# A change to a kernel

A Trainium2 kernel in Tile for eight cores. Each change is traced through the code before it is run; then its result is given, and at the end why.

## The inputs

From the reference program:

~~~python
kernel_name = 'mk_xattn_ffn_d1_seqx_r8_8c8be4'
~~~

The reference program's inputs, by name, type and shape, before any split over the cores:

~~~text
x: bfloat16 [4, 256, 256]
ctx_2048: bfloat16 [4, 256, 256]
mask_Bx1xS2_ff0: bfloat16 [4, 1, 256]
L0_ffn_gate_w: bfloat16 [16, 256]
L0_ffn_w1: bfloat16 [16, 176, 256]
L0_ffn_w2: bfloat16 [16, 256, 176]
L0_ffn_w3: bfloat16 [16, 176, 256]
L0_ffn_sw1: bfloat16 [352, 256]
L0_ffn_sw2: bfloat16 [256, 352]
L0_ffn_sw3: bfloat16 [352, 256]
~~~

## The kernel

This version passes the check below.

~~~python
import concourse.bass as bass
from concourse import mybir
from concourse.libnrt import PhysicalAddress, get_dma_mask_from_physical, logical_to_physical_core_id
from concourse.masks import make_identity
F32 = mybir.dt.float32
BF16 = mybir.dt.bfloat16
I16 = mybir.dt.int16
ALU = mybir.AluOpType
ACTF = mybir.ActivationFunctionType
AX = mybir.AxisListType
ENG = mybir.EngineType
ALL8 = ("core_a", "core_b", "hbm")
INTER = 176
UNIT = 352
NU = 9
SH = 8
def input_shard_spec():
    return {
        "x": (("core_a", "core_b"), "hbm", None),
        "ctx_2048": (("core_a", "core_b"), None, None),
        "mask_Bx1xS2_ff0": (("core_a", "core_b"), None, None),
        "L0_ffn_w1": (ALL8, None, None),
        "L0_ffn_w2": (ALL8, None, None),
        "L0_ffn_w3": (ALL8, None, None),
    }
def kernel(tc, ins, outs):
    nc = tc.nc
    x, ctx, mask = ins["x"], ins["ctx_2048"], ins["mask_Bx1xS2_ff0"]
    out = outs[0]
    groups = [list(range(8))]
    V, S, G, T = nc.vector, nc.scalar, nc.gpsimd, nc.tensor
    with tc.sbuf_pool(name="cst", bufs=1) as cp, tc.sbuf_pool(name="wk", bufs=3) as wk, \
            tc.psum_pool(name="ps", bufs=5) as pp, tc.psum_pool(name="ph", bufs=2) as ph, \
            tc.psum_pool(name="py", bufs=1) as py, \
            tc.manual_schedule(engines={ENG.PE, ENG.Activation, ENG.DVE, ENG.Pool, ENG.SP}):
        def ct(shape, dt, name):
            return cp.tile(shape, dt, name=name)
        def ps(shape, dt, name):
            return pp.tile(shape, dt, name=name, tag="ps")
        def pt(shape, dt, name):
            return ph.tile(shape, dt, name=name, tag="ph")
        x_sb = ct([128, 256], BF16, "x_sb")
        c_sb = ct([128, 2, 256], BF16, "c_sb")
        mk = ct([128, 256], BF16, "mk")
        gw = ct([16, 256], BF16, "gw")
        nat = {}
        def load_up(nm, w):
            t = ct([88, 4, 256], BF16, nm + "n")
            nc.sync.dma_start(out=t[:], in_=w.rearrange("(c p) d -> p c d", p=88))
            nat[nm] = t
        nc.scalar.dma_start(out=x_sb[:], in_=x.rearrange("b s d -> (b s) d"))
        nc.sync.dma_start(out=c_sb[:], in_=ctx.rearrange("b (h p) n -> p (b h) n", p=128))
        S.preload_act_table(ACTF.Silu)
        load_up("w1", ins["L0_ffn_w1"].rearrange("e i d -> (e i) d"))
        load_up("w3", ins["L0_ffn_w3"].rearrange("e i d -> (e i) d"))
        t = ct([128, 2, 2, INTER], BF16, "w2n")
        for e in range(2):
            nc.sync.dma_start(out=t[:, :, e, :], in_=ins["L0_ffn_w2"][e, :, :].rearrange("(h p) i -> p h i", p=128))
        nat["w2"] = t
        nc.sync.dma_start(out=gw[:], in_=ins["L0_ffn_gate_w"][:, :])
        nc.sync.dma_start(out=mk[:], in_=mask[0, 0:1, :].broadcast_to([128, 256]))
        load_up("sw1", ins["L0_ffn_sw1"])
        load_up("sw3", ins["L0_ffn_sw3"])
        t = ct([128, 2, UNIT], BF16, "sw2n")
        nc.sync.dma_start(out=t[:], in_=ins["L0_ffn_sw2"].rearrange("(h p) i -> p h i", p=128))
        nat["sw2"] = t
        idf = ct([128, 128], F32, "idf")
        idb = ct([128, 128], BF16, "idb")
        one = ct([1, 128], F32, "one")
        mhalf = ct([128, 1], F32, "mhalf")
        am = ct([1, 2], F32, "am")
        ama = ct([1, 8, 2], F32, "ama")
        W1 = ct([128, NU, 2, UNIT], BF16, "W1")
        W3 = ct([128, NU, 2, UNIT], BF16, "W3")
        W2 = ct([128, NU, 3, 256], BF16, "W2")
        my1 = ct([128, 2, UNIT], BF16, "my1")
        my3 = ct([128, 2, UNIT], BF16, "my3")
        my2 = ct([128, 3, 256], BF16, "my2")
        fin = ct([128, 256], BF16, "fin")
        every = ct([128, 8, 256], BF16, "every")
        h_all = ct([128, NU, 384], BF16, "h_all")
        s_all = ct([128, NU, UNIT], BF16, "s_all")
        V.memset(every[:], 0.0)
        with tc.collective(replica_groups=groups, shared_outs=[ama[:], W1[:, 0:8], W3[:, 0:8], W2[:, 0:8], every[:]], sems=5) as cc:
            s_am, s_w1, s_w3, s_w2, s_out = cc.sems
            make_identity(nc, idf[:])
            make_identity(nc, idb[:])
            V.memset(one[:], 1.0 / 448.0)
            V.memset(mhalf[:], -0.5)
            V.memset(my2[96:128, 2, :], 0.0)
            V.memset(W2[96:128, SH, 2, :], 0.0)
            G.memset(h_all[:, :, UNIT:384], 0.0)
            def up_t(nm):
                p = ps([128, 2, UNIT], BF16, "wt")
                for k in range(2):
                    for c in range(4):
                        T.transpose(p[:, k, c * 88:(c + 1) * 88], nat[nm][:, c, k * 128:(k + 1) * 128], idb[0:88, 0:88])
                return p
            def down_t(src):
                p = ps([128, 3, 256], BF16, "wt")
                for c, n in ((0, 128), (1, 128), (2, 96)):
                    for hh in range(2):
                        T.transpose(p[0:n, c, hh * 128:(hh + 1) * 128], src[:, hh, c * 128:c * 128 + n], idb[:])
                return p
            def down_e(dst, p, e1):
                e1(dst[:, 0:2, :], p[:, 0:2, :])
                e1(dst[0:96, 2, :], p[0:96, 2, :])
            def share(dst, src, sem):
                cc.remote_dma_broadcast_einops(dst[:, 0:8].rearrange("p r k i -> p r (k i)"), src[:].rearrange("p k i -> p (k i)"),
                                               remote_sem=sem, repeat="R p f -> S p R f")
            st = ct([128, 6], F32, "st")
            mv = ct([128, 2], F32, "mv")
            ve = ct([128, 1], F32, "ve")
            rstd = ct([128, 1], F32, "rstd")
            xc = ct([128, 256], F32, "xc")
            xn = ct([128, 256], F32, "xn")
            rm = ct([128, 1], F32, "rm")
            pm = ct([128, 2], F32, "pm")
            amc = ct([1, 1], F32, "amc")
            V.bn_stats(st[:], x_sb[:])
            V.bn_aggr(mv[:], st[:])
            V.tensor_scalar(ve[:], mv[:, 1:2], 1e-5, None, ALU.add)
            G.tensor_tensor(rstd[:], ve[:], mhalf[:], ALU.pow)
            V.tensor_scalar(xc[:], x_sb[:], mv[:, 0:1], None, ALU.subtract)
            V.tensor_reduce(pm[:, 1:2], c_sb[:], AX.XY, ALU.max, apply_absolute_value=True)
            V.tensor_reduce(rm[:], xc[:], AX.X, ALU.max, apply_absolute_value=True)
            V.tensor_scalar(pm[:, 0:1], rm[:], rstd[:], 1e-12, ALU.mult, ALU.max)
            p1 = up_t("w1")
            pc = ps([1, 128], F32, "pc")
            T.transpose(pc[:], pm[:, 1:2], idf[:])
            px = pt([1, 128], F32, "px")
            T.transpose(px[:], pm[:, 0:1], idf[:])
            V.tensor_reduce(amc[:], pc[:], AX.X, ALU.max)
            V.tensor_reduce(am[:, 0:1], px[:], AX.X, ALU.max)
            V.tensor_scalar(am[:, 1:2], amc[:], 1e-12, None, ALU.max)
            S.mul(xn[:], xc[:], rstd[:])
            S.copy(my1[:], p1[:])
            cc.remote_dma_broadcast_einops(ama[:], am[:], remote_sem=s_am, repeat="R p f -> S p R f")
            share(W1, my1, s_w1)
            xnT = py.tile([128, 256], F32, name="xnT", tag="py")
            for k in range(2):
                T.transpose(xnT[:, k * 128:(k + 1) * 128], xn[:, k * 128:(k + 1) * 128], idf[:])
            xnS = ct([128, 256], F32, "xnS")
            S.copy(xnS[:], xnT[:])
            p3 = up_t("w3")
            V.tensor_copy(my3[:], p3[:])
            share(W3, my3, s_w3)
            gwf = ct([16, 256], F32, "gwf")
            xm = ct([128, 256], F32, "xm")
            G.tensor_copy(gwf[:], gw[:])
            G.tensor_tensor(xm[:], x_sb[:], mk[:], ALU.add)
            cc.wait_inc(s_am, 16, acquire=[ama[:]])
            amp = pt([128, 8, 2], F32, "amp")
            T.matmul(amp[:].rearrange("p r c -> p (r c)"), one[:], ama[:].rearrange("p r c -> p (r c)"), start=True, stop=True)
            amx = ct([128, 2], F32, "amx")
            sc = ct([128, 2], F32, "sc")
            inv = ct([128, 1], F32, "inv")
            V.tensor_reduce(amx[:], amp[:].rearrange("p r c -> p c r"), AX.X, ALU.max)
            V.reciprocal(sc[:], amx[:])
            qx = ct([128, 256], BF16, "qx")
            qc = ct([128, 512], BF16, "qc")
            vx, vmx, mx, yx = (ct([128, 256], BF16, n) for n in ("vx", "vmx", "mx", "yx"))
            vc, vmc, mc, yc = (ct([128, 512], BF16, n) for n in ("vc", "vmc", "mc", "yc"))
            xsx = ct([128, 256], F32, "xsx")
            xsc = ct([128, 512], F32, "xsc")
            cf = c_sb[:].rearrange("p h n -> p (h n)")
            h0, h1 = slice(0, 256), slice(256, 512)
            def floor_(vm, v):
                V.tensor_scalar(vm, v, 2.0 ** -6, 16.0, ALU.max, ALU.mult)
            def magic(m, vm):
                V.tensor_scalar(m.bitcast(I16), vm.bitcast(I16), 0x7F80, 0x0040, ALU.bitwise_and, ALU.bitwise_or)
            def add(y, xs, m):
                V.scalar_tensor_tensor(y, xs, -448.0, m, ALU.max, ALU.add)
            S.activation(vx[:], xnS[:], ACTF.Abs, scale=sc[:, 0:1])
            S.activation(vc[:, h1], cf[:, h1], ACTF.Abs, scale=sc[:, 1:2])
            S.activation(vc[:, h0], cf[:, h0], ACTF.Abs, scale=sc[:, 1:2])
            G.tensor_scalar(xsc[:, h1], cf[:, h1], sc[:, 1:2], 448.0, ALU.mult, ALU.min)
            G.tensor_scalar(xsc[:, h0], cf[:, h0], sc[:, 1:2], 448.0, ALU.mult, ALU.min)
            V.tensor_scalar(xsx[:], xnS[:], sc[:, 0:1], 448.0, ALU.mult, ALU.min)
            V.tensor_tensor(inv[:], amx[:, 0:1], amx[:, 1:2], ALU.mult)
            floor_(vmx[:], vx[:])
            magic(mx[:], vmx[:])
            floor_(vmc[:, h1], vc[:, h1])
            add(yx[:], xsx[:], mx[:])
            magic(mc[:, h1], vmc[:, h1])
            floor_(vmc[:, h0], vc[:, h0])
            add(yc[:, h1], xsc[:, h1], mc[:, h1])
            magic(mc[:, h0], vmc[:, h0])
            V.tensor_tensor(qx[:], yx[:], mx[:], ALU.subtract)
            G.tensor_tensor(qc[:, h1], yc[:, h1], mc[:, h1], ALU.subtract)
            add(yc[:, h0], xsc[:, h0], mc[:, h0])
            V.tensor_tensor(qc[:, h0], yc[:, h0], mc[:, h0], ALU.subtract)
            p2 = down_t(nat["w2"][:].rearrange("p h e i -> p h (e i)"))
            down_e(my2, p2, S.copy)
            share(W2, my2, s_w2)
            gwp = pt([128, 2, 16], F32, "gwp")
            for k in range(2):
                T.transpose(gwp[:, k, :], gwf[:, k * 128:(k + 1) * 128], idf[0:16, 0:16])
            gwT = ct([128, 2, 16], F32, "gwT")
            S.mul(gwT[:], gwp[:], 0.5)
            q1 = up_t("sw1")
            S.copy(W1[:, SH], q1[:])
            q3 = up_t("sw3")
            S.copy(W3[:, SH], q3[:])
            q2 = down_t(nat["sw2"])
            warm = pt([128, 512], F32, "warm")
            def busy(n, cols=512):
                for _ in range(n):
                    T.matmul(warm[:, 0:cols], idb[:], cf[:, 0:cols], start=True, stop=True)
            busy(2)
            at = ps([128, 256], F32, "at")
            for k in range(2):
                T.matmul(at[:], qx[:, k * 128:(k + 1) * 128], qc[:, k * 256:(k + 1) * 256], start=k == 0, stop=k == 1)
            x1 = ct([128, 256], F32, "x1")
            rsum = ct([128, 1], F32, "rsum")
            V.scalar_tensor_tensor(x1[:], at[:], inv[:], xm[:], ALU.mult, ALU.add, accum_out=rsum[:])
            busy(2)
            st2 = ct([128, 6], F32, "st2")
            mv2 = ct([128, 2], F32, "mv2")
            ve2 = ct([128, 1], F32, "ve2")
            rs2 = ct([128, 1], F32, "rs2")
            tf = ct([128, 256], F32, "tf")
            V.tensor_scalar(tf[:], x1[:], 256.0, rsum[:], ALU.mult, ALU.subtract)
            V.bn_stats(st2[:], x1[:])
            tpf = pt([128, 2, 128], F32, "tpf")
            for k in range(2):
                T.transpose(tpf[:, k, :], tf[:, k * 128:(k + 1) * 128], idf[:])
            busy(1)
            tT = ct([128, 2, 128], BF16, "tT")
            tTf = ct([128, 2, 128], F32, "tTf")
            S.copy(tT[:], tpf[:])
            V.bn_aggr(mv2[:], st2[:])
            V.tensor_copy(tTf[:], tpf[:])
            V.tensor_scalar(ve2[:], mv2[:, 1:2], 1e-5, 65536.0, ALU.add, ALU.mult)
            G.tensor_tensor(rs2[:], ve2[:], mhalf[:], ALU.pow)
            cc.wait_inc(s_w1, 16, acquire=[W1[:, 0:8]])
            cc.wait_inc(s_w3, 16, acquire=[W3[:, 0:8]])
            cc.wait_inc(s_w2, 16, acquire=[W2[:, 0:8]])
            order = [SH] + list(range(8))
            yp = py.tile([128, 256], F32, name="yp", tag="py")
            hT = {}
            def mm_a(u):
                a = ps([128, UNIT], F32, "a")
                for k in range(2):
                    T.matmul(a[:], tT[:, k, :], W1[:, u, k, :], start=k == 0, stop=k == 1)
                S.activation(s_all[:, u, :], a[:], ACTF.Silu, scale=rs2[:])
            def mm_b(u):
                b = ps([128, UNIT], F32, "b")
                for k in range(2):
                    T.matmul(b[:], tT[:, k, :], W3[:, u, k, :], start=k == 0, stop=k == 1)
                if u == SH:
                    V.scalar_tensor_tensor(h_all[:, u, 0:UNIT], b[:], rs2[:], s_all[:, u, :], ALU.mult, ALU.mult)
                else:
                    for e in range(2):
                        c = slice(e * INTER, (e + 1) * INTER)
                        V.scalar_tensor_tensor(h_all[:, u, c], b[:, c], g[:, 2 * u + e:2 * u + e + 1], s_all[:, u, c], ALU.mult, ALU.mult)
            def tr(u):
                hp = pt([128, 3, 128], BF16, "hp")
                for c in range(3):
                    T.transpose(hp[:, c, :], h_all[:, u, c * 128:(c + 1) * 128], idb[:])
                hT[u] = ct([128, 3, 128], BF16, f"hT{u}")
                S.copy(hT[u][:], hp[:])
            def mm_y(u):
                n = order.index(u)
                for c in range(3):
                    T.matmul(yp[:], hT[u][:, c, :], W2[:, u, c, :], start=n == 0 and c == 0, stop=n == NU - 1 and c == 2)
            m8 = ct([128, 8], F32, "m8")
            d = ct([128, 16], F32, "d")
            th = ct([128, 16], F32, "th")
            den = ct([128, 16], F32, "den")
            ex = ct([128, 16], F32, "ex")
            sm = ct([128, 1], F32, "sm")
            gm = ct([128, 16], F32, "gm")
            g = ct([128, 16], F32, "g")
            mm_a(SH)
            lgp = pt([128, 16], F32, "lgp")
            for k in range(2):
                T.matmul(lgp[:], tTf[:, k, :], gwT[:, k, :], start=k == 0, stop=k == 1)
            V.max(m8[:], lgp[:])
            V.tensor_scalar(d[:], lgp[:], m8[:, 0:1], None, ALU.subtract)
            mm_a(0)
            S.activation(th[:], d[:], ACTF.Tanh, scale=rs2[:])
            mm_a(1)
            V.tensor_scalar(den[:], th[:], -1.0, 1.0, ALU.mult, ALU.add)
            V.reciprocal(den[:], den[:])
            V.scalar_tensor_tensor(ex[:], th[:], 1.0, den[:], ALU.add, ALU.mult, accum_out=sm[:])
            mm_b(SH)
            V.scalar_tensor_tensor(gm[:], lgp[:], m8[:, 1:2], ex[:], ALU.is_ge, ALU.mult)
            V.reciprocal(sm[:], sm[:])
            V.tensor_scalar(g[:], gm[:], sm[:], rs2[:], ALU.mult, ALU.mult)
            mm_a(2)
            mm_b(0)
            down_e(W2[:, SH], q2, S.copy)
            for i in range(1, 8):
                tr(order[i - 1])
                if i + 2 < 8:
                    mm_a(i + 2)
                mm_b(i)
                if i >= 4:
                    mm_y(order[i - 4])
            tr(6)
            mm_y(order[4])
            tr(7)
            for i in range(5, 9):
                mm_y(order[i])
            V.tensor_tensor(fin[:], yp[:], x1[:], ALU.add)
            for arm in tc.SwitchCoreId([ENG.Pool]):
                node, rank = arm.node_id_4, arm.logical % 8
                first = arm.logical - rank
                def phys(r):
                    return logical_to_physical_core_id(first + r, node, trn_type="TRN2")
                to = PhysicalAddress.from_phys(phys(0), node_id=node)
                cc.remote_dma(every[:, rank, :], fin[:], remote_sem=s_out, pid=to.pnc, routing_id=to.rid,
                              dma_engine_mask=get_dma_mask_from_physical(phys(rank), phys(0)))
                if rank == 0:
                    total = sum(get_dma_mask_from_physical(phys(r), phys(0)).bit_count() for r in range(8))
                    cc.wait_inc(s_out, total, acquire=[every[:]])
        nc.sync.dma_start(out=out.rearrange("b s d -> (b s) d").rearrange("(r p) f -> p r f", p=128), in_=every[:])
~~~

## The check

Each version is built for the chip and then run in the instruction-level simulator with its race detector on. The run must end, and the outputs must be finite and agree with the reference within bounds. A version can fail by a data race, a semaphore race, a deadlock, NaN or inf, wrong values, a read of memory that it has not written, or a refusal by the build. The simulator fills memory that was never written with NaN and refuses most reads of bytes that still belong to an earlier tile. Tile gives a tile its slot at its first write; tiles of one tag take their slots in the order in which the code first writes them, while other ready work may be reordered; a deadlock over slots is found when the kernel is built. The race detector takes semaphore waits and drains, with what follows from them, as order. Queue order serves between TensorE's matmuls and transposes, except in the row-tile case below; on another engine it does not order a compute instruction's write after an earlier compute instruction's read, whatever the distance. It also counts as data races, when nothing orders them, two engines on one PSUM bank and 32-partition quadrant, reads included; two matmuls from different row tiles of one tiling mode into one bank and quadrant; and two Pool instructions in which different Q7 cores both read or both write the same 16 partitions, the cores being counted from each operand's start partition. A wait on an engine's compute instruction covers its earlier compute instructions. Most reads of SBUF or PSUM bytes last written under another tensor's name are refused, padding included.

## Change 1, to the kernel above

~~~diff
--- before.py
+++ after.py
@@ -12,8 +12,10 @@
 ALL8 = ("core_a", "core_b", "hbm")
 INTER = 176
 UNIT = 352
+PAD = 384 - UNIT
 NU = 9
 SH = 8
+REST = UNIT - 8 * PAD
 def input_shard_spec():
     return {
         "x": (("core_a", "core_b"), "hbm", None),
@@ -29,7 +31,7 @@
     out = outs[0]
     groups = [list(range(8))]
     V, S, G, T = nc.vector, nc.scalar, nc.gpsimd, nc.tensor
-    with tc.sbuf_pool(name="cst", bufs=1) as cp, tc.sbuf_pool(name="wk", bufs=3) as wk, \
+    with tc.sbuf_pool(name="cst", bufs=1) as cp, \
             tc.psum_pool(name="ps", bufs=5) as pp, tc.psum_pool(name="ph", bufs=2) as ph, \
             tc.psum_pool(name="py", bufs=1) as py, \
             tc.manual_schedule(engines={ENG.PE, ENG.Activation, ENG.DVE, ENG.Pool, ENG.SP}):
@@ -43,33 +45,34 @@
         c_sb = ct([128, 2, 256], BF16, "c_sb")
         mk = ct([128, 256], BF16, "mk")
         gw = ct([16, 256], BF16, "gw")
+        w2n = ct([128, 2, 384], BF16, "w2n")
+        sw2n = ct([128, 2, REST], BF16, "sw2n")
         nat = {}
         def load_up(nm, w):
             t = ct([88, 4, 256], BF16, nm + "n")
             nc.sync.dma_start(out=t[:], in_=w.rearrange("(c p) d -> p c d", p=88))
             nat[nm] = t
-        nc.scalar.dma_start(out=x_sb[:], in_=x.rearrange("b s d -> (b s) d"))
+        nc.sync.dma_start(out=x_sb[:], in_=x.rearrange("b s d -> (b s) d"))
         nc.sync.dma_start(out=c_sb[:], in_=ctx.rearrange("b (h p) n -> p (b h) n", p=128))
         S.preload_act_table(ACTF.Silu)
         load_up("w1", ins["L0_ffn_w1"].rearrange("e i d -> (e i) d"))
         load_up("w3", ins["L0_ffn_w3"].rearrange("e i d -> (e i) d"))
-        t = ct([128, 2, 2, INTER], BF16, "w2n")
-        for e in range(2):
-            nc.sync.dma_start(out=t[:, :, e, :], in_=ins["L0_ffn_w2"][e, :, :].rearrange("(h p) i -> p h i", p=128))
-        nat["w2"] = t
         nc.sync.dma_start(out=gw[:], in_=ins["L0_ffn_gate_w"][:, :])
         nc.sync.dma_start(out=mk[:], in_=mask[0, 0:1, :].broadcast_to([128, 256]))
+        for e in range(2):
+            nc.sync.dma_start(out=w2n[:, :, e * INTER:(e + 1) * INTER], in_=ins["L0_ffn_w2"][e, :, :].rearrange("(h p) i -> p h i", p=128))
         load_up("sw1", ins["L0_ffn_sw1"])
         load_up("sw3", ins["L0_ffn_sw3"])
-        t = ct([128, 2, UNIT], BF16, "sw2n")
-        nc.sync.dma_start(out=t[:], in_=ins["L0_ffn_sw2"].rearrange("(h p) i -> p h i", p=128))
-        nat["sw2"] = t
+        sw2 = ins["L0_ffn_sw2"].rearrange("(h p) i -> p h i", p=128)
+        nc.sync.dma_start(out=sw2n[:], in_=sw2[:, :, 8 * PAD:UNIT])
+        pid = nc.sync.partition_id()
+        nc.sync.dma_start(out=w2n[:, :, UNIT:384], in_=sw2[:, :, bass.ds(pid * PAD, PAD)])
         idf = ct([128, 128], F32, "idf")
         idb = ct([128, 128], BF16, "idb")
         one = ct([1, 128], F32, "one")
         mhalf = ct([128, 1], F32, "mhalf")
-        am = ct([1, 2], F32, "am")
-        ama = ct([1, 8, 2], F32, "ama")
+        am = {c: ct([1, 1], F32, "am" + c) for c in "xc"}
+        ama = {c: ct([1, 9, 1], F32, "ama" + c) for c in "xc"}
         W1 = ct([128, NU, 2, UNIT], BF16, "W1")
         W3 = ct([128, NU, 2, UNIT], BF16, "W3")
         W2 = ct([128, NU, 3, 256], BF16, "W2")
@@ -80,34 +83,28 @@
         every = ct([128, 8, 256], BF16, "every")
         h_all = ct([128, NU, 384], BF16, "h_all")
         s_all = ct([128, NU, UNIT], BF16, "s_all")
+        make_identity(nc, idf[:])
+        make_identity(nc, idb[:])
+        V.memset(mhalf[:], -0.5)
+        V.memset(one[:], 1.0 / 448.0)
+        for c in "xc":
+            V.memset(ama[c][:, 8, :], 1e-12)
         V.memset(every[:], 0.0)
-        with tc.collective(replica_groups=groups, shared_outs=[ama[:], W1[:, 0:8], W3[:, 0:8], W2[:, 0:8], every[:]], sems=5) as cc:
-            s_am, s_w1, s_w3, s_w2, s_out = cc.sems
-            make_identity(nc, idf[:])
-            make_identity(nc, idb[:])
-            V.memset(one[:], 1.0 / 448.0)
-            V.memset(mhalf[:], -0.5)
-            V.memset(my2[96:128, 2, :], 0.0)
-            V.memset(W2[96:128, SH, 2, :], 0.0)
-            G.memset(h_all[:, :, UNIT:384], 0.0)
+        with tc.collective(replica_groups=groups, sems=6,
+                           shared_outs=[ama["x"][:, 0:8], ama["c"][:, 0:8], W1[:, 0:8], W3[:, 0:8], W2[:, 0:8], every[:]]) as cc:
+            s_ax, s_ac, s_w1, s_w3, s_w2, s_out = cc.sems
+            s_am = {"x": s_ax, "c": s_ac}
             def up_t(nm):
                 p = ps([128, 2, UNIT], BF16, "wt")
                 for k in range(2):
                     for c in range(4):
                         T.transpose(p[:, k, c * 88:(c + 1) * 88], nat[nm][:, c, k * 128:(k + 1) * 128], idb[0:88, 0:88])
                 return p
-            def down_t(src):
-                p = ps([128, 3, 256], BF16, "wt")
-                for c, n in ((0, 128), (1, 128), (2, 96)):
-                    for hh in range(2):
-                        T.transpose(p[0:n, c, hh * 128:(hh + 1) * 128], src[:, hh, c * 128:c * 128 + n], idb[:])
-                return p
-            def down_e(dst, p, e1):
-                e1(dst[:, 0:2, :], p[:, 0:2, :])
-                e1(dst[0:96, 2, :], p[0:96, 2, :])
             def share(dst, src, sem):
                 cc.remote_dma_broadcast_einops(dst[:, 0:8].rearrange("p r k i -> p r (k i)"), src[:].rearrange("p k i -> p (k i)"),
                                                remote_sem=sem, repeat="R p f -> S p R f")
+            def send_max(c):
+                cc.remote_dma_broadcast_einops(ama[c][:, 0:8], am[c][:], remote_sem=s_am[c], repeat="R p f -> S p R f")
             st = ct([128, 6], F32, "st")
             mv = ct([128, 2], F32, "mv")
             ve = ct([128, 1], F32, "ve")
@@ -115,48 +112,50 @@
             xc = ct([128, 256], F32, "xc")
             xn = ct([128, 256], F32, "xn")
             rm = ct([128, 1], F32, "rm")
-            pm = ct([128, 2], F32, "pm")
-            amc = ct([1, 1], F32, "amc")
+            cm = ct([128, 1], F32, "cm")
+            dg = ct([128, 128], F32, "dg")
             V.bn_stats(st[:], x_sb[:])
             V.bn_aggr(mv[:], st[:])
             V.tensor_scalar(ve[:], mv[:, 1:2], 1e-5, None, ALU.add)
             G.tensor_tensor(rstd[:], ve[:], mhalf[:], ALU.pow)
+            V.tensor_reduce(cm[:], c_sb[:], AX.XY, ALU.max, apply_absolute_value=True)
             V.tensor_scalar(xc[:], x_sb[:], mv[:, 0:1], None, ALU.subtract)
-            V.tensor_reduce(pm[:, 1:2], c_sb[:], AX.XY, ALU.max, apply_absolute_value=True)
+            pc = ps([1, 128], F32, "pc")
+            T.transpose(pc[:], cm[:], idf[:])
+            V.tensor_reduce(am["c"][:], pc[:], AX.X, ALU.max)
+            send_max("c")
             V.tensor_reduce(rm[:], xc[:], AX.X, ALU.max, apply_absolute_value=True)
-            V.tensor_scalar(pm[:, 0:1], rm[:], rstd[:], 1e-12, ALU.mult, ALU.max)
+            S.mul(dg[:], idf[:], rstd[:])
+            S.mul(xn[:], xc[:], rstd[:])
             p1 = up_t("w1")
-            pc = ps([1, 128], F32, "pc")
-            T.transpose(pc[:], pm[:, 1:2], idf[:])
             px = pt([1, 128], F32, "px")
-            T.transpose(px[:], pm[:, 0:1], idf[:])
-            V.tensor_reduce(amc[:], pc[:], AX.X, ALU.max)
-            V.tensor_reduce(am[:, 0:1], px[:], AX.X, ALU.max)
-            V.tensor_scalar(am[:, 1:2], amc[:], 1e-12, None, ALU.max)
-            S.mul(xn[:], xc[:], rstd[:])
+            T.matmul(px[:], rm[:], dg[:], start=True, stop=True)
+            V.tensor_reduce(am["x"][:], px[:], AX.X, ALU.max)
+            send_max("x")
             S.copy(my1[:], p1[:])
-            cc.remote_dma_broadcast_einops(ama[:], am[:], remote_sem=s_am, repeat="R p f -> S p R f")
             share(W1, my1, s_w1)
-            xnT = py.tile([128, 256], F32, name="xnT", tag="py")
-            for k in range(2):
-                T.transpose(xnT[:, k * 128:(k + 1) * 128], xn[:, k * 128:(k + 1) * 128], idf[:])
-            xnS = ct([128, 256], F32, "xnS")
-            S.copy(xnS[:], xnT[:])
-            p3 = up_t("w3")
-            V.tensor_copy(my3[:], p3[:])
-            share(W3, my3, s_w3)
             gwf = ct([16, 256], F32, "gwf")
             xm = ct([128, 256], F32, "xm")
             G.tensor_copy(gwf[:], gw[:])
             G.tensor_tensor(xm[:], x_sb[:], mk[:], ALU.add)
-            cc.wait_inc(s_am, 16, acquire=[ama[:]])
-            amp = pt([128, 8, 2], F32, "amp")
-            T.matmul(amp[:].rearrange("p r c -> p (r c)"), one[:], ama[:].rearrange("p r c -> p (r c)"), start=True, stop=True)
-            amx = ct([128, 2], F32, "amx")
-            sc = ct([128, 2], F32, "sc")
+            amp, amx, sc = {}, {}, {}
             inv = ct([128, 1], F32, "inv")
-            V.tensor_reduce(amx[:], amp[:].rearrange("p r c -> p c r"), AX.X, ALU.max)
-            V.reciprocal(sc[:], amx[:])
+            def spread(c):
+                cc.wait_inc(s_am[c], 16, acquire=[ama[c][:, 0:8]])
+                amp[c] = pt([128, 9], F32, "amp" + c)
+                T.matmul(amp[c][:], one[:], ama[c][:, :, 0], start=True, stop=True)
+                amx[c], sc[c] = ct([128, 1], F32, "amx" + c), ct([128, 1], F32, "sc" + c)
+            def amax(c):
+                V.tensor_reduce(amx[c][:], amp[c][:], AX.X, ALU.max)
+            def scale(c):
+                V.reciprocal(sc[c][:], amx[c][:])
+            spread("c")
+            xnT = py.tile([128, 256], F32, name="xnT", tag="py")
+            for k in range(2):
+                T.transpose(xnT[:, k * 128:(k + 1) * 128], xn[:, k * 128:(k + 1) * 128], idf[:])
+            xnS = ct([128, 256], F32, "xnS")
+            p3 = up_t("w3")
+            spread("x")
             qx = ct([128, 256], BF16, "qx")
             qc = ct([128, 512], BF16, "qc")
             vx, vmx, mx, yx = (ct([128, 256], BF16, n) for n in ("vx", "vmx", "mx", "yx"))
@@ -171,43 +170,50 @@
                 V.tensor_scalar(m.bitcast(I16), vm.bitcast(I16), 0x7F80, 0x0040, ALU.bitwise_and, ALU.bitwise_or)
             def add(y, xs, m):
                 V.scalar_tensor_tensor(y, xs, -448.0, m, ALU.max, ALU.add)
-            S.activation(vx[:], xnS[:], ACTF.Abs, scale=sc[:, 0:1])
-            S.activation(vc[:, h1], cf[:, h1], ACTF.Abs, scale=sc[:, 1:2])
-            S.activation(vc[:, h0], cf[:, h0], ACTF.Abs, scale=sc[:, 1:2])
-            G.tensor_scalar(xsc[:, h1], cf[:, h1], sc[:, 1:2], 448.0, ALU.mult, ALU.min)
-            G.tensor_scalar(xsc[:, h0], cf[:, h0], sc[:, 1:2], 448.0, ALU.mult, ALU.min)
-            V.tensor_scalar(xsx[:], xnS[:], sc[:, 0:1], 448.0, ALU.mult, ALU.min)
-            V.tensor_tensor(inv[:], amx[:, 0:1], amx[:, 1:2], ALU.mult)
-            floor_(vmx[:], vx[:])
-            magic(mx[:], vmx[:])
+            amax("c")
+            scale("c")
+            S.activation(vc[:, h1], cf[:, h1], ACTF.Abs, scale=sc["c"][:])
+            S.copy(xnS[:], xnT[:])
+            S.activation(vc[:, h0], cf[:, h0], ACTF.Abs, scale=sc["c"][:])
+            V.tensor_scalar(xsc[:], cf, sc["c"][:], 448.0, ALU.mult, ALU.min)
             floor_(vmc[:, h1], vc[:, h1])
-            add(yx[:], xsx[:], mx[:])
+            amax("x")
             magic(mc[:, h1], vmc[:, h1])
+            scale("x")
+            S.activation(vx[:], xnS[:], ACTF.Abs, scale=sc["x"][:])
             floor_(vmc[:, h0], vc[:, h0])
             add(yc[:, h1], xsc[:, h1], mc[:, h1])
+            G.tensor_tensor(qc[:, h1], yc[:, h1], mc[:, h1], ALU.subtract)
+            V.tensor_scalar(xsx[:], xnS[:], sc["x"][:], 448.0, ALU.mult, ALU.min)
             magic(mc[:, h0], vmc[:, h0])
+            floor_(vmx[:], vx[:])
+            add(yc[:, h0], xsc[:, h0], mc[:, h0])
+            G.tensor_tensor(qc[:, h0], yc[:, h0], mc[:, h0], ALU.subtract)
+            magic(mx[:], vmx[:])
+            V.tensor_tensor(inv[:], amx["x"][:], amx["c"][:], ALU.mult)
+            add(yx[:], xsx[:], mx[:])
             V.tensor_tensor(qx[:], yx[:], mx[:], ALU.subtract)
-            G.tensor_tensor(qc[:, h1], yc[:, h1], mc[:, h1], ALU.subtract)
-            add(yc[:, h0], xsc[:, h0], mc[:, h0])
-            V.tensor_tensor(qc[:, h0], yc[:, h0], mc[:, h0], ALU.subtract)
-            p2 = down_t(nat["w2"][:].rearrange("p h e i -> p h (e i)"))
-            down_e(my2, p2, S.copy)
-            share(W2, my2, s_w2)
+            S.copy(my3[:], p3[:])
+            share(W3, my3, s_w3)
+            q1 = up_t("sw1")
+            S.copy(W1[:, SH], q1[:])
+            q3 = up_t("sw3")
+            V.tensor_copy(W3[:, SH], q3[:])
             gwp = pt([128, 2, 16], F32, "gwp")
             for k in range(2):
                 T.transpose(gwp[:, k, :], gwf[:, k * 128:(k + 1) * 128], idf[0:16, 0:16])
             gwT = ct([128, 2, 16], F32, "gwT")
             S.mul(gwT[:], gwp[:], 0.5)
-            q1 = up_t("sw1")
-            S.copy(W1[:, SH], q1[:])
-            q3 = up_t("sw3")
-            S.copy(W3[:, SH], q3[:])
-            q2 = down_t(nat["sw2"])
+            p2 = ps([128, 3, 256], BF16, "wt")
+            for c in range(3):
+                for hh in range(2):
+                    T.transpose(p2[:, c, hh * 128:(hh + 1) * 128], w2n[:, hh, c * 128:(c + 1) * 128], idb[:])
+            S.copy(my2[:], p2[:])
+            share(W2, my2, s_w2)
             warm = pt([128, 512], F32, "warm")
             def busy(n, cols=512):
                 for _ in range(n):
                     T.matmul(warm[:, 0:cols], idb[:], cf[:, 0:cols], start=True, stop=True)
-            busy(2)
             at = ps([128, 256], F32, "at")
             for k in range(2):
                 T.matmul(at[:], qx[:, k * 128:(k + 1) * 128], qc[:, k * 256:(k + 1) * 256], start=k == 0, stop=k == 1)
@@ -220,25 +226,27 @@
             ve2 = ct([128, 1], F32, "ve2")
             rs2 = ct([128, 1], F32, "rs2")
             tf = ct([128, 256], F32, "tf")
+            tT = ct([128, 2, 128], BF16, "tT")
+            tTf = ct([128, 2, 128], F32, "tTf")
             V.tensor_scalar(tf[:], x1[:], 256.0, rsum[:], ALU.mult, ALU.subtract)
             V.bn_stats(st2[:], x1[:])
-            tpf = pt([128, 2, 128], F32, "tpf")
+            tpf = ps([128, 2, 128], F32, "tpf")
             for k in range(2):
                 T.transpose(tpf[:, k, :], tf[:, k * 128:(k + 1) * 128], idf[:])
             busy(1)
-            tT = ct([128, 2, 128], BF16, "tT")
-            tTf = ct([128, 2, 128], F32, "tTf")
             S.copy(tT[:], tpf[:])
             V.bn_aggr(mv2[:], st2[:])
-            V.tensor_copy(tTf[:], tpf[:])
             V.tensor_scalar(ve2[:], mv2[:, 1:2], 1e-5, 65536.0, ALU.add, ALU.mult)
             G.tensor_tensor(rs2[:], ve2[:], mhalf[:], ALU.pow)
+            V.tensor_copy(tTf[:], tpf[:])
             cc.wait_inc(s_w1, 16, acquire=[W1[:, 0:8]])
             cc.wait_inc(s_w3, 16, acquire=[W3[:, 0:8]])
             cc.wait_inc(s_w2, 16, acquire=[W2[:, 0:8]])
-            order = [SH] + list(range(8))
             yp = py.tile([128, 256], F32, name="yp", tag="py")
             hT = {}
+            done = []
+            def chunks(u):
+                return ((0, REST),) if u == SH else tuple((c, 128) for c in range(3))
             def mm_a(u):
                 a = ps([128, UNIT], F32, "a")
                 for k in range(2):
@@ -248,22 +256,30 @@
                 b = ps([128, UNIT], F32, "b")
                 for k in range(2):
                     T.matmul(b[:], tT[:, k, :], W3[:, u, k, :], start=k == 0, stop=k == 1)
-                if u == SH:
-                    V.scalar_tensor_tensor(h_all[:, u, 0:UNIT], b[:], rs2[:], s_all[:, u, :], ALU.mult, ALU.mult)
-                else:
-                    for e in range(2):
-                        c = slice(e * INTER, (e + 1) * INTER)
-                        V.scalar_tensor_tensor(h_all[:, u, c], b[:, c], g[:, 2 * u + e:2 * u + e + 1], s_all[:, u, c], ALU.mult, ALU.mult)
+                return b
+            def gate(u, b):
+                for e in range(2):
+                    c = slice(e * INTER, (e + 1) * INTER)
+                    V.scalar_tensor_tensor(h_all[:, u, c], b[:, c], g[:, 2 * u + e:2 * u + e + 1], s_all[:, u, c], ALU.mult, ALU.mult)
+            def gate_shared(b):
+                n = 8 * PAD
+                V.scalar_tensor_tensor(h_all[:, 0:8, UNIT:384], b[:, 0:n].rearrange("p (r c) -> p r c", r=8), rs2[:],
+                                       s_all[:, SH, 0:n].rearrange("p (r c) -> p r c", r=8), ALU.mult, ALU.mult)
+                V.scalar_tensor_tensor(h_all[:, SH, 0:REST], b[:, n:UNIT], rs2[:], s_all[:, SH, n:UNIT], ALU.mult, ALU.mult)
             def tr(u):
                 hp = pt([128, 3, 128], BF16, "hp")
-                for c in range(3):
-                    T.transpose(hp[:, c, :], h_all[:, u, c * 128:(c + 1) * 128], idb[:])
                 hT[u] = ct([128, 3, 128], BF16, f"hT{u}")
-                S.copy(hT[u][:], hp[:])
+                for c, n in chunks(u):
+                    T.transpose(hp[0:n, c, :], h_all[:, u, c * 128:c * 128 + n], idb[:])
+                if u == SH:
+                    S.copy(hT[u][0:REST, 0, :], hp[0:REST, 0, :])
+                else:
+                    S.copy(hT[u][:], hp[:])
             def mm_y(u):
-                n = order.index(u)
-                for c in range(3):
-                    T.matmul(yp[:], hT[u][:, c, :], W2[:, u, c, :], start=n == 0 and c == 0, stop=n == NU - 1 and c == 2)
+                done.append(u)
+                for c, n in chunks(u):
+                    T.matmul(yp[:], hT[u][0:n, c, :], W2[0:n, u, c, :], start=len(done) == 1 and c == 0,
+                             stop=len(done) == NU and c == chunks(u)[-1][0])
             m8 = ct([128, 8], F32, "m8")
             d = ct([128, 16], F32, "d")
             th = ct([128, 16], F32, "th")
@@ -278,31 +294,38 @@
                 T.matmul(lgp[:], tTf[:, k, :], gwT[:, k, :], start=k == 0, stop=k == 1)
             V.max(m8[:], lgp[:])
             V.tensor_scalar(d[:], lgp[:], m8[:, 0:1], None, ALU.subtract)
+            S.activation(th[:], d[:], ACTF.Tanh, scale=rs2[:])
+            bs = mm_b(SH)
             mm_a(0)
-            S.activation(th[:], d[:], ACTF.Tanh, scale=rs2[:])
-            mm_a(1)
+            gate_shared(bs)
             V.tensor_scalar(den[:], th[:], -1.0, 1.0, ALU.mult, ALU.add)
             V.reciprocal(den[:], den[:])
             V.scalar_tensor_tensor(ex[:], th[:], 1.0, den[:], ALU.add, ALU.mult, accum_out=sm[:])
-            mm_b(SH)
             V.scalar_tensor_tensor(gm[:], lgp[:], m8[:, 1:2], ex[:], ALU.is_ge, ALU.mult)
             V.reciprocal(sm[:], sm[:])
             V.tensor_scalar(g[:], gm[:], sm[:], rs2[:], ALU.mult, ALU.mult)
-            mm_a(2)
-            mm_b(0)
-            down_e(W2[:, SH], q2, S.copy)
-            for i in range(1, 8):
-                tr(order[i - 1])
-                if i + 2 < 8:
-                    mm_a(i + 2)
-                mm_b(i)
-                if i >= 4:
-                    mm_y(order[i - 4])
-            tr(6)
-            mm_y(order[4])
+            q2 = ps([128, 256], BF16, "q2")
+            for hh in range(2):
+                T.transpose(q2[0:REST, hh * 128:(hh + 1) * 128], sw2n[:, hh, :], idb[:])
+            for u in range(1, 5):
+                mm_a(u)
+                if u == 1:
+                    S.copy(W2[0:REST, SH, 0, :], q2[0:REST, :])
+            tr(SH)
+            for u in range(8):
+                if u + 5 < 8:
+                    mm_a(u + 5)
+                gate(u, mm_b(u))
+                if u >= 1:
+                    tr(u - 1)
+                if u == 5:
+                    mm_y(SH)
+                if u >= 6:
+                    mm_y(2 * (u - 6))
+                    mm_y(2 * (u - 6) + 1)
             tr(7)
-            for i in range(5, 9):
-                mm_y(order[i])
+            for u in range(4, 8):
+                mm_y(u)
             V.tensor_tensor(fin[:], yp[:], x1[:], ALU.add)
             for arm in tc.SwitchCoreId([ENG.Pool]):
                 node, rank = arm.node_id_4, arm.logical % 8
~~~

### Trace

1. The hunks in order.
- Constants `PAD = 32`, `REST = 96`; unused pool `wk` goes.
- Loads: x moves to the sync queue; `w2n` becomes `[128, 2, 384]`, `sw2n` `[128, 2, 96]`; one DMA has a register offset `pid * PAD`.
- `am`/`ama` split into x and c; `ama` is `[1, 9, 1]`, slot 8 memset. Identities and constants move ahead of the collective; six semaphores.
- `down_t`, `down_e` and the memsets of `my2`, `W2`, `h_all` go.
- x maximum through a matmul with `dg`; c maximum sent first.
- Quantisation reordered; `xsc` on Vector, `qc` on Pool.
- `p2` evacuated whole; `tpf` moves from tag "ph" to "ps".
- Shared unit's first 256 hidden columns go into the eight slots' padding; its own slot keeps 96. Main loop reordered.

2. Loads of `w2n`. Columns 0:176 (e=0), 176:352 (e=1), and `w2n[:, :, UNIT:384]`, 32 wide. All 384 are written, so the three 128-column transposes into `p2` read nothing unwritten. `sw2n` takes `sw2[:, :, 256:352]`, 96 wide, matching REST. For pid 0, 3, 7 the register slice is 0:32, 96:128, 224:256; each is inside 352.

3. Does the pid agree with the slot? Core r's `my2` goes to slot r of `W2[:, 0:8]`, and `gate_shared` puts shared columns 32r to 32r+31 into `h_all[:, r, 352:384]`. So pid must be the rank, 0 to 7, in the group `list(range(8))`. `partition_id()` has no body here, and the Trainium skill does not say how it numbers; the printed lines give nothing against it.

4. Removed memsets: are there readers of bytes now unwritten? `h_all[:, 0:8, 352:384]` is written by `gate_shared`; 0:352 by the two halves of `gate`. For SH, only `h_all[:, SH, 0:REST]` is written, and `chunks(SH)` is `((0, 96),)`, so `tr(SH)` reads exactly 96 columns. `hp[0:96, 0, :]` is copied to `hT[SH][0:96, 0, :]`, and `mm_y(SH)` contracts 96 rows against `W2[0:96, SH, 0, :]`, written from `q2[0:REST, :]`. `my2` is written over all 128 partitions by `S.copy(my2[:], p2[:])`. No unwritten byte is read.

5. Algebra of the shared unit. Chunk 2 of slot r holds columns 256:384, its last 32 rows of `W2` being sw2 columns 32r on. The views `b[:, 0:256]` and `s_all[:, SH, 0:256]` as `(r c)` with r=8 give c=32. The eight pads plus 96 make 352, each counted once, with factor `rs2` and no router gate, as in the old SH branch.

6. Maxima. `px` = `rm.T @ dg` with `dg` = identity times `rstd`, so entry j is `rm[j]*rstd[j]` plus zeros; shape `[1, 128]`, fp32 into PSUM. The floor 1e-12 moved: `ama[c][:, 8, :]` is memset and `amp` multiplies all nine by 1/448 before the maximum. `spread` waits with `acquire=[ama[c][:, 0:8]]`; the remaining column is Vector's memset, a tracked dependency. Peers write only 0:8. Is the count 16 still right for one element? It was 16 for `[1, 2]` and for the `[128, 704]` broadcasts alike, so it does not follow from payload size; each of s_ax and s_ac receives one such broadcast and has one wait.

7. Slots of "ph" (2), in first-write order: px, ampc, ampx, gwp, warm, lgp, hp(SH), hp0 on. ampx needs px freed by `V.tensor_reduce(am["x"]...)`, which precedes `amax("c")` on Vector. gwp needs `amax("c")`; warm needs `amax("x")`; lgp needs `S.mul(gwT...)`; hp(SH) needs the last `busy(1)`, earlier on PE; hp0 needs lgp's last reader, `gm`, which does not depend on hp0.

8. Slots of "ps" (5): pc, p1, p3, q1, q3, p2, at, tpf, aSH, bSH, a0, q2, a1, a2, a3, a4, a5, b0, and so on. p2 waits for pc's reduce; at for `S.copy(my1)`; tpf for `S.copy(my3)`; aSH for q1's copy; bSH for q3's Vector copy; a0 for `S.copy(my2)`; q2 for at's `x1`; a1 for both tpf copies; a2 for aSH's Silu; a3 for `gate_shared`; a4 for a0's Silu; a5 for a1's Silu; b0 for the q2 copy, which sits on Scalar after a1's Silu. Every release stands earlier and none needs a later PE instruction.

9. Could the engines circle? Scalar's `th` precedes Silu of a0 and waits for `d`; Vector gets `d` from lgp, which PE issues before bSH and a0. Vector's `gate_shared` needs bSH and Silu SH, both already issuable. In the loop, u=0: a5, b0, gate 0. Middle u=3: no mm_a beyond a7 at u=2; b3, gate 3, `tr(2)`. Last u=7: b7, gate 7, `tr(6)`, mm_y 2 and 3; then `tr(7)`, mm_y 4 to 7. Each transpose waits for an already issued gate. No circle.

10. Quantisation order. Scalar: Abs h1, copy xnS, Abs h0, Abs vx. Vector: floor h1 after Abs h1; `amax("x")` and `scale("x")` need ampx, which PE issues after p3 and the "c" spread. Abs vx follows `scale("x")`; `floor_(vmx)` follows that. Pool's `qc` h1 and h0 each follow their `add`. All inputs of `at` are written. Across cores, each core sends both maxima before its own waits, so the waits cannot hold up either of these sends.

11. Accumulation in `yp`. `done` fills SH, 0, 1, 2, 3, 4 to 7: nine entries. `start` is true only for SH, c=0; `stop` at unit 7, c=2. The first matmul uses K=96 and the rest K=128. Is that two row tiles in one bank? Both start at partition 0, and the Trainium skill on TensorE ties the row position to where the operands start, so neither uses another row tile position; they stand in queue order. `yp` uses 1,024 bytes of its bank, and the output covers all 128 partitions each time.

12. Bank conflicts. `tpf` is read by Scalar and Vector in different instructions; the dependency tracking orders engine pairs on one tensor's bank, and `tT`'s copy precedes `tTf`'s. `b[:, 0:256]` has one PSUM input beside SBUF `s_all`, within the limit of one PSUM tensor input for VectorE. Pool operands are all in SBUF and start at partition 0, so the core split agrees.

13. Names and legality. `g` is bound before the first `gate` call. Quantities `amx`, `sc`, `amp` are dicts filled by `spread` before `amax`. `q2` has 256 bf16 columns, output partitions 0:96. Inputs of the `REST` matmul all start at partition 0. The freed SBUF roughly covers the additions.

14. Weighing. No read lacks a writer, no slot cycle appears, and the shared unit's split sums correctly. The riskiest new access is `sw2[:, :, bass.ds(pid * PAD, PAD)]`: it stays in bounds for 0 to 7 and pairs with `gate_shared`'s `(r c)` view if pid is the rank. The forecast is a pass, the rest of the risk lying in that numbering.

Verdict before the run: it passes the check (chance of passing: 80 in 100).

### Result

The version passed the check.

## Why change 1 passed

A near version read memory that it had not written, or went out of bounds:

~~~text
concourse.bass_interp.WorkerFailure: Worker process crashed during simulation: 1 (exit code 1), 3 (exit code 1), 4 (exit code 1), 5 (exit code 1), 6 (exit code 1), 7 (exit code 1), 8 (exit code 1)
Worker 1 raised RuntimeError: Attempt to read data for sbuf tensor scx_231 (id: 50) accessed memory that's uninitialized
(The other workers' errors are in this exception's `raised`, and on stderr.)
~~~

From that version to this one:

~~~diff
--- before.py
+++ after.py
@@ -176,5 +176,4 @@
             S.copy(xnS[:], xnT[:])
             S.activation(vc[:, h0], cf[:, h0], ACTF.Abs, scale=sc["c"][:])
-            S.activation(vx[:], xnS[:], ACTF.Abs, scale=sc["x"][:])
             V.tensor_scalar(xsc[:], cf, sc["c"][:], 448.0, ALU.mult, ALU.min)
             floor_(vmc[:, h1], vc[:, h1])
@@ -182,4 +181,5 @@
             magic(mc[:, h1], vmc[:, h1])
             scale("x")
+            S.activation(vx[:], xnS[:], ACTF.Abs, scale=sc["x"][:])
             floor_(vmc[:, h0], vc[:, h0])
             add(yc[:, h1], xsc[:, h1], mc[:, h1])
~~~

The easiest place to break was the order in which the code writes the x scale and reads it. `scale("x")` is `V.reciprocal(sc[c][:], amx[c][:])`, the only writer of `sc["x"]`. Its readers are `S.activation(vx[:], xnS[:], ACTF.Abs, scale=sc["x"][:])` and the later `V.tensor_scalar(xsx[:], ...)`. In this version both are written after `scale("x")`, so Tile records each as a read after that write and makes Scalar wait for Vector.

In the near version the activation stood right after the second `vc` activation, before `amax("x")` and `scale("x")`. At that point nothing had written `sc["x"]`, so there was no write to wait for; the later reciprocal could only be ordered after the read. The message shows this: `sbuf tensor scx_231` is the tile named `"sc" + c` for x, read while uninitialized. Moving that one line is the whole difference between the two versions.

The deciding rule comes from Tile's tracking of accesses in the order the code traces them, and from the message: a dependency reaches back only to a write already written in the code. The cross-core part holds too: `cc.wait_inc` holds later accesses of its `acquire=` buffers, and `T.matmul(amp[c][:], ...)` reading `ama[c]` follows it.

On a chip. No chip run of this version is shown, and a pass in the simulator leaves that open.

The trace in hindsight. Step 10 decided it: "Abs vx follows `scale("x")`; `floor_(vmx)` follows that", the very order the near version broke. Step 14 named the `pid * PAD` load as riskiest instead.

Step 8 is right at "aSH for q1's copy; bSH for q3's Vector copy". The tag-"ps" sequence is pc, p1, p3, q1, q3, p2, at, tpf, aSH, bSH, so with five slots in order aSH, the ninth, follows q1, the fourth, and bSH follows q3: these recount correctly.

Step 13's "roughly covers" was not summed. Step 3 left `partition_id()` open; the pass settles that its numbering matches the slots on the simulator.

To carry over. When a tile is split and its producers and readers are reordered across engines in Tile, check that every reader is written after the tile's first write; no dependency reaches forward to a later write.
